# A change to a kernel

A Trainium2 kernel in raw Bass. Each change is traced through the code before it is run; then its result is given, and at the end why.

## The inputs

From the reference program:

~~~python
kernel_name = 'mk_vit_tower_cls_d2_tok_img1024_r4_52c7d8'
~~~

The reference program's inputs, by name, type and shape:

~~~text
x: float32 [16, 3, 96, 96]
cls_tok: float32 [1, 1, 256]
L0_tok_W_lin: float32 [256, 768]
L0_tok_b_lin: float32 [256]
L0_tok_class_token: float32 [1, 1, 256]
L0_tok_position_embeddings: float32 [1, 37, 256]
L0_attn_Wq: float32 [256, 1024]
L0_attn_Wk: float32 [256, 1024]
L0_attn_Wv: float32 [256, 1024]
L0_attn_Wg: float32 [256, 1024]
L0_attn_Wa: float32 [256, 16]
L0_attn_ba: float32 [16]
L0_attn_Wo: float32 [1024, 256]
L0_attn_gn_w: float32 [1024]
L0_attn_gn_b: float32 [1024]
L0_ffn_w_q: float32 [256, 512]
L0_ffn_w_k: float32 [256, 512]
L0_ffn_w_gate: float32 [256, 64]
L0_ffn_value_experts: float32 [8, 8, 256, 64]
L0_ffn_output_experts: float32 [8, 8, 64, 256]
L1_attn_key: float32 [512, 2, 256]
L1_attn_value: float32 [512, 2, 256]
L1_attn_mag_q: float32 []
L1_attn_dir_q: float32 [256, 256]
L1_attn_A_q: float32 [8, 256]
L1_attn_B_q: float32 [256, 8]
L1_attn_bias_q: float32 [256]
L1_attn_mag_v: float32 []
L1_attn_dir_v: float32 [256, 256]
L1_attn_A_v: float32 [8, 256]
L1_attn_B_v: float32 [256, 8]
L1_attn_bias_v: float32 [256]
L1_attn_k_w: float32 [256, 256]
L1_attn_k_b: float32 [256]
L1_attn_out_w: float32 [256, 256]
L1_attn_out_b: float32 [256]
L1_ffn_choice_w: float32 [8, 256]
L1_ffn_w1: float32 [8, 256, 512]
L1_ffn_w2: float32 [8, 512, 256]
~~~

## The kernel

This version passes the check below. Parts that the changes do not touch are left out, as marked.

~~~python
from contextlib import ExitStack
import numpy as np
import concourse.bass as bass
from concourse import mybir
F32 = mybir.dt.float32
F32R = mybir.dt.float32r
BF16 = mybir.dt.bfloat16
I32 = mybir.dt.int32
ALU = mybir.AluOpType
ACT = mybir.ActivationFunctionType
AXX = mybir.AxisListType.X
B, S, D = 16, 38, 256
T = B * S
HB, HT = B // 2, T // 2
NP = 36
KC = D // 128
FC0 = 6
GMAX = 114
H0, C0 = 16, 8
# ... lines 20 to 25 stand in the diff
RING = 4
RAW, SPLIT, PIECE = 3, 5, 1024
NX = 20500
NACT = 4 * T
EPS = 1e-5
VEC = dict(b_lin=(0, 2), cls=(2, 2), class_tok=(4, 2), bias_q=(6, 2), k_b=(8, 2), out_b=(10, 2),
           gn_w=(12, 8), gn_b=(20, 8), mag_q=(28, 1), mag_v=(29, 1), even=(30, 1), odd=(31, 1))
NVEC = 32
CST = dict(ident=(0, 128), mean=(128, 128), ones=(256, 128), gn_block=(384, 128), after=(512, 128),
           neg_upto=(640, 128), pos_of=(768, S), image_of=(806, 6 * B), iota=(902, CAP), desc=(911, E0),
           position=(919, S))
# ... lines 37 to 40 left out
def psum_order():
    out = []
    add = lambda reader, *name: out.append((name, reader))
    halves = (0, 1)
    def norm(n):
        for hf in halves:
            add("dve", "mean", n, hf)
        for hf in halves:
            add("act", "var", n, hf)
    for hf in halves:
        for mc in range(KC):
# ... lines 52 to 75 left out
        for kc in range(KC):
# ... lines 77 to 89 left out
        for hf in halves:
# ... lines 91 to 95 left out
    for hf in halves:
# ... lines 97 to 100 left out
    for c in range(-1, C1):
# ... lines 102 to 114 left out
        if c < C1 - 1:
            for hf in halves:
                add("dve", "pv1", c + 1, hf)
        if c < C1 - 2:
            if c >= 0:
                project1(c + 2)
            for e in range(2):
# ... lines 122 to 141 stand in the diff
    norm(3)
    add("dve", "route")
    for g2 in range(3):
# ... lines 145 to 149 left out
    for hf in halves:
# ... lines 151 to 159 left out
    for hf in halves:
        for mc in range(KC):
# ... lines 162 to 182 left out
PIECES = pieces()
# ... lines 184 to 186 left out
SPLITS1 = {-1: {2: (16,), 6: (17,)}, 0: {1: (18,), 3: (19,), 5: (20,), 7: (21,)},
           1: {0: (22,), 1: (23,), 3: (24,), 5: (25,), 7: (26,)}, 2: {0: (27,), 2: (28,), 4: (29,)}, 3: {}}
MASKS = 11
def build(nc, io):
    with ExitStack() as ctx:
        def sem(name):
            return ctx.enter_context(nc.semaphore(name))
        def sb(name, shape, dt=F32):
            return ctx.enter_context(nc.sbuf_tensor(name, shape, dt))
        h = sb("h", [128, KC, T])
        hn = sb("hn", [128, KC, T])
        hn_hi = sb("hn_hi", [128, KC, T], F32R)
        hn_lo = sb("hn_lo", [128, KC, T], F32R)
# ... lines 200 to 207 stand in the diff
        vec = sb("vec", [128, NVEC])
        rows = sb("rows", [128, 16 + 256])
        tokadd = sb("tokadd", [128, KC, S])
        eps_col = sb("eps_col", [128, 1])
        one_col = sb("one_col", [128, 1])
        ln_one = sb("ln_one", [128, 1])
        after = sb("after", [128, 128], F32R)
        kb_even_odd = sb("kb_even_odd", [128, 2, KC])
# ... lines 216 to 220 left out
        ident = cst[:, 0:128]
        def const(name):
            o, n = CST[name]
            return cst[:, o:o + n]
        def constb(name):
            o, n = CSB[name]
            return csb[:, o:o + n]
        def col(name, i=0):
            o = VEC[name][0] + i
            return vec[:, o:o + 1]
# ... lines 231 to 242 left out
        cut = Cut(small_w)
        wgate1 = cut(128, "p (k n) -> p k n", k=KC)
        wa0 = cut(32, "p (k n) -> p k n", k=KC)
        dora_w = [cut(512, "p (k n) -> p k n", k=KC) for _ in range(2)]
        wk2, wout2 = (cut(512, "p (k n) -> p k n", k=KC) for _ in range(2))
        choice3 = cut(16, "p (k n) -> p k n", k=KC)
        cut = Cut(region_x)
# ... lines 250 to 253 left out
        cut = Cut(region_x)
# ... lines 255 to 271 left out
        junk = gsq[:, 0:D]
        assert cut.at <= NX
        fro = sb("fro", [128, 16])
        cut = Cut(region_x)
        q1, k1 = ([cut(T) for _ in range(2)] for _ in range(2))
        prob1 = [by_group(cut(1216)) for _ in range(2)]
# ... lines 278 to 284 stand in the diff
        onehot_t = cut(T // 2, dt=BF16)
# ... lines 286 to 298 stand in the diff
        pwork = cut(6 * E3, "p (g n) -> p g n", g=6)
        psum3 = cut(6, "p (g n) -> p g n", g=6)
        pspread = cut(6 * 128, "p (g n) -> p g n", g=6)
        pt = cut(2 * GMAX)
# ... lines 303 to 314 left out
        before = cut(S * S, "p (a b) -> p a b", a=S)
# ... lines 316 to 332 left out
        tiles_filled = sem("tiles_filled")
        act_evac = sem("act_evac")
        dve_evac = sem("dve_evac")
# ... lines 336 to 357 left out
        wo_mms = sem("wo_mms")
        wo_added = sem("wo_added")
        onehot_done = sem("onehot_done")
# ... lines 361 to 374 stand in the diff
        probs_done = sem("probs_done")
        spread_done = sem("spread_done")
        rank_done = sem("rank_done")
# ... lines 378 to 384 left out
        before_set = sem("before_set")
        def filled(*name):
            return TILE_NO[name] + 1
        def evacuated(*name):
            return READ_NO[name][1]
        def bank(*name):
            return ring[TILE_NO[name] % RING]
# ... lines 392 to 401 left out
        def part1(parts, i):
            if i < 2:
                return parts[i][0:GMAX, :]
            return parts[2][0:76, 152 * (i - 2):152 * (i - 1)]
# ... lines 406 to 409 left out
        def _(sp):
# ... lines 411 to 427 left out
            for m in range(2 * E3):
                if m == 0:
                    sp.wait_ge(wo_added, 2)
                elif 3 <= m < 6:
                    sp.wait_ge(lo_done, max(n for n in range(len(PIECES)) if n % RAW == m - 3) + 1)
# ... lines 433 to 443 left out
        def _(pe):
            mm = nc.tensor.matmul
            next_tile = [0]
            def open_tile(*name):
                n = next_tile[0]
                assert PSUM_TILES[n][0] == name, (PSUM_TILES[n], name)
                next_tile[0] += 1
                if n >= RING:
                    before_it, reader = PSUM_TILES[n - RING]
                    if reader == "act":
                        pe.wait_ge(act_evac, evacuated(*before_it))
                    else:
                        pe.wait_ge(dve_evac, evacuated(*before_it))
                return ring[n % RING]
# ... lines 458 to 481 left out
            def project(name, w, rhs, n_out=1):
                p = open_tile(*name)
                for kc in range(KC):
                    last = mm(p[:, 0:rhs.shape[2]], w[:, kc, :], rhs[:, kc, :],
                              start=(kc == 0), stop=(kc == KC - 1))
                last.then_inc(tiles_filled, 1)
# ... lines 488 to 491 left out
                    p = open_tile("tok", hf, mc)
# ... lines 493 to 535 left out
            for c in range(C0 + 3):
                if c < C0:
                    if c % 4 == 0:
                        w = piece("v0", c // 4)
                        for gi, (t0, r) in enumerate(GRP):
                            p = open_tile("v0", c // 4, gi)
                            for kc in range(KC):
                                tok = (slice(None), kc, slice(t0, t0 + r))
# ... lines 544 to 562 left out
                if c == C0 + 2:
                    pe.wait_ge(loaded["lora"], 16)
                    for w in range(2):
                        for kc in range(KC):
                            p = open_tile("dora", w, kc)
                            mm(p[:, 0:D], lora[:, (2 * w) * D + kc * 128:(2 * w) * D + (kc + 1) * 128],
                               lora[:, (2 * w + 1) * D:(2 * w + 2) * D], start=True, stop=True).then_inc(tiles_filled, 1)
                if c >= 3:
                    wo(c - 3)
                if 1 <= c <= C0:
# ... lines 573 to 575 left out
                    for hf in range(2):
                        p = open_tile("pv0", l, hf)
                        for par in range(2):
                            for gi, (t0, r) in enumerate(GRP):
                                if t0 // HT == hf:
# ... lines 581 to 583 left out
                                    hd = 128 * (l % 4) + 64 * par
# ... lines 585 to 599 left out
                if 1 <= c <= C0:
                    pe.wait_ge(gsq_read, c)
                    p = open_tile("gn", c - 1)
                    mm(p[:, 0:32], const("gn_block"), gsum, start=True, stop=True).then_inc(tiles_filled, 1)
            norm(1)
            pe.wait_ge(dora_sq, 4)
            p = open_tile("fro")
            mm(p[:, 0:4], const("ones"), fro[:, 0:4], start=True, stop=True).then_inc(tiles_filled, 1)
# ... lines 608 to 623 left out
            def score1(c, i):
                pe.wait_ge(act_evac, evacuated("k1", c, 1))
# ... lines 626 to 631 left out
                mm(p[0:r, 0:n], constb("ident")[0:r, 0:r], neg[0:r, 0:n], start=True, stop=True)
                for x, (t0, r) in enumerate(groups):
                    last = mm(p[0:r, x * r:(x + 1) * r], q1[c % 2][64 * par:64 * par + 64, t0:t0 + r],
                              k1[c % 2][64 * par:64 * par + 64, t0:t0 + r], start=False, stop=True,
                              skip_group_check=True)
                last.then_inc(tiles_filled, 1)
# ... lines 638 to 646 stand in the diff
                    for hf in range(2):
                        last = three(acc[mc][hf][:, 0:HT], w, (act_hi, act_lo), (slice(None), slice(at, at + 128)),
                                     (slice(None), slice(o + hf * HT, o + (hf + 1) * HT)),
                                     i == 0, i == E0 * C1 - 1)
                last.then_inc(expert_mms, 1)
# ... lines 652 to 661 left out
            def choose(j):
                if j < E0 * C1:
                    c, e = j // E0, j % E0
                    sel = constb("select")[0:64, (e * C1 + c) * 128:(e * C1 + c + 1) * 128]
                    for hf in range(2):
                        p = open_tile("sel", j, hf)
                        mm(p[:, 0:HT], sel, onehot_t[0:64, hf * HT:(hf + 1) * HT],
                           start=True, stop=True).then_inc(tiles_filled, 1)
            def weights_transposed(c):
                pe.wait_ge(prob1_done, 4 * c + 4)
# ... lines 672 to 685 left out
            def weighted_values(c):
                pe.wait_ge(dve_evac, evacuated("vt1", c, 1))
                pe.wait_ge(act_evac, evacuated("pt1", c, 2))
                for hf in range(2):
                    p = open_tile("pv1", c, hf)
# ... lines 691 to 712 left out
            pe.wait_ge(act_evac, evacuated("onehot_t", 1))
# ... lines 714 to 739 left out
                        value(E0 * (c + 2) + e)
            norm(2)
# ... lines 742 to 799 stand in the diff
                            o2t[:, :, hf * HT:(hf + 1) * HT])
            norm(3)
            pe.wait_ge(loaded["choice"], 16)
            p = open_tile("route")
# ... lines 804 to 831 left out
            pe.wait_ge(act_evac, evacuated("x_tok", 2))
# ... lines 833 to 852 left out
            for e in range(E3 + 1):
# ... lines 854 to 864 left out
                if e >= 1:
                    m = 2 * e - 1
                    pe.wait_ge(mlp_loaded[m % 6], 16 * (m // 6 + 1))
                    pe.wait_ge(act_evac, evacuated("hid", e - 1, 1))
# ... lines 869 to 895 left out
        def _(act):
            stepped = [0]
            A = nc.scalar.activation
# ... lines 899 to 922 left out
            def split(n):
                act.wait_ge(piece_loaded[n % RAW], 16 * (n // RAW + 1))
                if n >= SPLIT:
                    s, v = last_use(n - SPLIT)
                    act.wait_ge(s, v)
                width = PIECES[n][1]
                A(w_hi[:, n % SPLIT, 0:width], raw[:, n % RAW, 0:width], ACT.Copy).then_inc(hi_done, 1)
# ... lines 930 to 955 left out
            for c in range(C0 + 2):
                if c < C0:
                    for i in range(4):
# ... lines 959 to 962 left out
                        A(tanh_qk[i], bank(name, c, hf)[:, 0:HT], ACT.Tanh, scale=0.5).then_inc(tanh_done, 1)
                    for i in range(3):
# ... lines 965 to 968 left out
                        A(decay[i][0:r, :], bank("decay", c, i)[0:r, 0:4 * r], ACT.Exp).then_inc(act_evac, 1)
                if 1 <= c <= C0:
                    for hf in range(2):
# ... lines 972 to 974 left out
                        A(osb[(c - 1) % 2][:, hf * HT:(hf + 1) * HT], bank("pv0", c - 1, hf)[:, 0:HT],
                          ACT.Copy).then_inc(act_evac, 1)
                    act.wait_ge(act_evac, evacuated("pv0", c - 1, 1))
                    if c >= 2:
                        act.wait_ge(gsq_read, c - 1)
                    A(gsq, osb[(c - 1) % 2], ACT.Square).then_inc(gsq_done, 1)
                for n in SPLITS0[c]:
                    split(n)
                if c < C0:
                    for hf in range(2):
# ... lines 985 to 987 left out
                        A(tanh_g[c % 3][:, hf * HT:(hf + 1) * HT], bank("g0", c, hf)[:, 0:HT], ACT.Tanh,
                          scale=0.5).then_inc(act_evac, 1)
                if c >= 2:
# ... lines 991 to 995 left out
                    A(act_hi[:, o:o + T], osb[l % 2], ACT.Copy).then_inc(og_hi_done, 1)
            act.wait_ge(dve_evac, evacuated("dora", 1, 1))
            for w in range(2):
                for kc in range(KC):
                    A(junk[:, :], dora_w[w][:, kc, :], ACT.Square,
                      accum_out=fro[:, 2 * w + kc:2 * w + kc + 1]).then_inc(dora_sq, 1)
# ... lines 1002 to 1009 left out
            last.then_inc(act_evac, 1)
            def project1(c):
                for name, dst in (("q1", q1), ("k1", k1)):
                    for hf in range(2):
                        act.wait_ge(tiles_filled, filled(name, c, hf))
                        A(dst[c % 2][:, hf * HT:(hf + 1) * HT], bank(name, c, hf)[:, 0:HT],
                          ACT.Copy).then_inc(act_evac, 1)
            def exponential(c, i):
                pr = part1(prob1[c % 2], i)
                act.wait_ge(dve_evac, evacuated("score1", c, i))
                A(pr, pr, ACT.Exp, scale=64 ** -0.5).then_inc(exp1_done, 1)
# ... lines 1021 to 1033 stand in the diff
            for hf in range(2):
                act.wait_ge(tiles_filled, filled("onehot_t", hf))
                A(onehot_t[0:64, hf * HT:(hf + 1) * HT], bank("onehot_t", hf)[0:64, 0:HT],
                  ACT.Copy).then_inc(act_evac, 1)
            for j in range(3):
                choose(j)
            split(15)
            for c in range(-1, C1):
                for e in range(E0):
                    if c < C1 - 1 and e < E0 - 2:
# ... lines 1044 to 1052 stand in the diff
                                act.wait_ge(tiles_filled, filled("pv1", c, 1))
                            act.wait_ge(tiles_filled, filled("pt1", c + 1, i))
                            A(prob1t[i][0:r, :], bank("pt1", c + 1, i)[0:r, 0:4 * r], ACT.Copy).then_inc(act_evac, 1)
                    for n in SPLITS1[c].get(e, ()):
                        split(n)
# ... lines 1058 to 1064 stand in the diff
                if c < C1 - 2:
                    if c >= 0:
                        project1(c + 2)
# ... lines 1068 to 1098 stand in the diff
                last = A(pwork[0:r, a:b, :], pwork[0:r, a:b, :], ACT.Exp)
            last.then_inc(exp3_done, 1)
            for g2 in range(3):
                r = GRP[2 * g2][1]
                act.wait_ge(tiles_filled, filled("x_tok", g2))
                A(x_tok[0:r, 2 * g2:2 * g2 + 2, :], bank("x_tok", g2)[0:r, :].rearrange("p (g n) -> p g n", g=2),
                  ACT.Copy).then_inc(act_evac, 1)
            for hf in range(2):
                act.wait_ge(tiles_filled, filled("scatter_t", hf))
                p = bank("scatter_t", hf)
                A(scatter_t[0:72, hf * HT:(hf + 1) * HT], p[0:72, 0:HT], ACT.Copy).then_inc(act_evac, 1)
            for e in range(E3):
                for f2 in range(2):
# ... lines 1112 to 1115 left out
                    A(hid[e % 2][:, n * f2:n * f2 + n], bank("hid", e, f2)[:, 0:n], ACT.Silu).then_inc(act_evac, 1)
            for b2 in range(8):
                act.wait_ge(tiles_filled, filled("y_tok", b2))
                p = bank("y_tok", b2)
                A(y_tok[0:72, 2 * b2:2 * b2 + 2, :], p[0:72, :].rearrange("p (b n) -> p b n", b=2),
                  ACT.Copy).then_inc(act_evac, 1)
        @block.vector
        def _(dve):
            V = nc.vector
            stepped = [0]
            def settle(ins):
                ins.then_inc(dve_step, 1)
                stepped[0] += 1
                dve.wait_ge(dve_step, stepped[0])
            def norm(n, position_major=False):
                for hf in range(2):
                    dve.wait_ge(tiles_filled, filled("mean", n, hf))
                    p = bank("mean", n, hf)
                    if n:
                        dve.wait_ge(normed, 2 * (n - 1) + hf + 1)
                        dve.wait_ge(squared, 2 * (n - 1) + hf + 1)
# ... lines 1137 to 1142 stand in the diff
                    if position_major:
                        for kc in range(KC):
                            o = hn[:, kc, :].rearrange("p (s b) -> p b s", b=B)[:, hf * HB:(hf + 1) * HB, :]
                            last = V.tensor_tensor(o, images(hc[:, hf, kc]), images(rstd[:, hf]), ALU.mult)
# ... lines 1147 to 1162 left out
            for hf in range(2):
                for mc in range(KC):
                    dve.wait_ge(tiles_filled, filled("tok", hf, mc))
# ... lines 1166 to 1170 left out
            dve.wait_ge(dve_evac, evacuated("tok", 1, KC - 1))
# ... lines 1172 to 1182 left out
            dve.wait_ge(loaded["rows"], 16)
# ... lines 1184 to 1195 left out
            def v_tiles(quad, some=range(6)):
                for gi in some:
                    r = GRP[gi][1]
                    dve.wait_ge(tiles_filled, filled("v0", quad, gi))
                    V.tensor_copy(v0[quad][0:r, gi, :], bank("v0", quad, gi)[0:r, :]).then_inc(dve_evac, 1)
# ... lines 1201 to 1266 left out
            for w in range(2):
                dve.wait_ge(loaded[f"dora{w}"], 16)
                for kc in range(KC):
                    dve.wait_ge(tiles_filled, filled("dora", w, kc))
                    p = bank("dora", w, kc)
                    V.tensor_tensor(dora_w[w][:, kc, :], dora_w[w][:, kc, :], p[:, 0:D], ALU.add).then_inc(dve_evac, 1)
# ... lines 1273 to 1281 left out
            dve.wait_ge(tiles_filled, filled("fro"))
            p = bank("fro")
            V.tensor_copy(fro[:, 10:14], p[:, 0:4]).then_inc(dve_evac, 1)
            dve.wait_ge(dve_evac, evacuated("fro"))
            f2 = fro[:, 10:14].rearrange("p (w k) -> p w k", w=2)
            V.tensor_tensor(fro[:, 4:6], f2[:, :, 0], f2[:, :, 1], ALU.add).then_inc(fro_done, 1)
            dve.wait_ge(act_evac, evacuated("gate1"))
# ... lines 1289 to 1302 left out
            def score1(c, i):
                r, n = (GMAX, 4) if i < 2 else (76, 2)
                dve.wait_ge(tiles_filled, filled("score1", c, i))
                p3 = bank("score1", c, i)[0:r, 0:n * r].rearrange("p (x j) -> p x j", x=n)
                nm = negmax1[0:r, 4 * i:4 * i + n]
# ... lines 1308 to 1310 left out
                V.tensor_tensor(part1(prob1[c % 2], i).rearrange("p (x j) -> p x j", x=n), p3,
                                nm.unsqueeze(2).to_broadcast([r, n, r]), ALU.add).then_inc(dve_evac, 1)
            def weights1(c, i):
# ... lines 1314 to 1320 left out
                V.tensor_tensor(sm, sm, gmax[0:r, g0_:g1_, 2 * c + i % 2], ALU.mult).then_inc(scale1_done, 1)
            def value(j):
                for hf in range(2):
# ... lines 1324 to 1328 left out
                    else:
                        dve.wait_ge(act_evac, evacuated("sel", j, hf))
# ... lines 1331 to 1333 left out
            def values_transposed(c):
                for i, (r, a, b) in enumerate(both):
                    dve.wait_ge(tiles_filled, filled("vt1", c, i))
                    if c:
                        dve.wait_ge(tiles_filled, filled("pv1", c - 1, 1))
                    V.tensor_tensor(vals[0:r, a:b, :].rearrange("p g (h k) -> p g h k", h=2),
                                    bank("vt1", c, i)[0:r, 0:128 * (b - a)].rearrange("p (g h k) -> p g h k", h=2, k=64),
                                    gmax[0:r, a:b, 2 * c:2 * c + 2].unsqueeze(3).to_broadcast([r, b - a, 2, 64]),
                                    ALU.mult).then_inc(dve_evac, 1)
            def low_half(c):
                for hf in range(2):
# ... lines 1345 to 1352 stand in the diff
                i = E0 * c + e
                if i >= 4:
                    dve.wait_ge(expert_mms, i - 3)
# ... lines 1356 to 1365 stand in the diff
            for i in range(4):
                weights1(0, i)
            value(1)
            for c in range(-1, C1):
# ... lines 1370 to 1386 left out
            dve.wait_ge(expert_mms, E0 * C1)
            for hf in range(2):
                for mc in range(KC):
                    hh = h[:, mc, hf * HT:(hf + 1) * HT]
                    last = V.tensor_tensor(hh, hh, acc[mc][hf][:, 0:HT], ALU.add)
                last.then_inc(experts_added, 1)
# ... lines 1393 to 1432 stand in the diff
                    p = bank("out2", hf, mc)
                    hh = h[:, mc, :].rearrange("p (b s) -> p s b", s=S)[:, 19 * hf:19 * hf + 19, :]
                    V.scalar_tensor_tensor(hh, p[:, 0:HT].rearrange("p (s b) -> p s b", b=B), col("out_b", mc), hh,
# ... lines 1436 to 1461 left out
            V.tensor_copy(pt[:, 0:GMAX].rearrange("p (i s) -> p i s", i=3),
                          p[:, 0:S].unsqueeze(1).to_broadcast([128, 3, S])).then_inc(dve_evac, 1)
# ... lines 1464 to 1468 left out
            dve.wait_ge(before_set, 1)
# ... lines 1470 to 1472 left out
            V.tensor_copy(ranks[:, 1:3], ranks[:, 0:1].to_broadcast([128, 2, S])).then_inc(rank_done, 1)
            dve.wait_ge(tiles_filled, filled("rank_t"))
            p = bank("rank_t")
            V.tensor_copy(ptt[0:GMAX, :], p[0:GMAX, 0:256]).then_inc(dve_evac, 1)
# ... lines 1477 to 1502 left out
        def _(pool):
            G = nc.gpsimd
            G.memset(eps_col[:, :], EPS)
            G.memset(one_col[:, :], 1.0).then_inc(consts_set, 1)
# ... lines 1507 to 1509 left out
            G.memset(exponents[:, 2:4], -1.0).then_inc(consts_set, 1)
            pool.wait_ge(consts_set, 2)
            stepped = [0]
            def settle(ins):
                ins.then_inc(pool_step, 1)
                stepped[0] += 1
                pool.wait_ge(pool_step, stepped[0])
            def split(n):
                width = PIECES[n][1]
                pool.wait_ge(hi_done, n + 1)
                G.tensor_tensor(w_lo[:, n % SPLIT, 0:width], raw[:, n % RAW, 0:width],
                                w_hi[:, n % SPLIT, 0:width].bitcast(F32), ALU.subtract).then_inc(lo_done, 1)
# ... lines 1522 to 1543 left out
            for c in range(C0 + 2):
# ... lines 1545 to 1555 left out
                if 1 <= c <= C0:
# ... lines 1557 to 1562 left out
                    G.tensor_scalar(gshift[l % 2], gtmp, half_b[:, l:l + 1], None, ALU.add).then_inc(gscale_done, 1)
            split(14)
            pool.wait_ge(fro_done, 1)
            settle(G.tensor_tensor(fro[:, 6:8], fro[:, 4:6], exponents[:, 0:2], ALU.pow))
            settle(G.tensor_scalar(fro[:, 6:8], fro[:, 6:8], 1e-8, None, ALU.add))
# ... lines 1568 to 1597 stand in the diff
                last = G.tensor_tensor(pspread[0:r, g].rearrange("p (b e) -> p b e", e=E3),
                                       probs[0:r, g, :].unsqueeze(1).to_broadcast([r, B, E3]),
                                       image_of[0:r, g].unsqueeze(2).to_broadcast([r, B, E3]), ALU.mult)
            last.then_inc(spread_done, 1)
            pool.wait_ge(pick_done, 1)
            G.tensor_tensor(pickw[0:GMAX, :].rearrange("p (a c) -> p a c", c=CAP),
                            pick[0:GMAX, :].rearrange("p (a c) -> p a c", c=CAP),
                            ptt[0:GMAX, 0:128].unsqueeze(2).to_broadcast([GMAX, 128, CAP]),
                            ALU.mult).then_inc(pickw_done, 1)
def constants():
# ... lines 1608 to 1624 left out
    put(f, CST, "position", np.tile(np.arange(S), (128, 1)))
# ... lines 1626 to 1632 left out
    put(b, CSB, "same_pos", np.tile(np.where(i[:, None] % 32 // B == np.arange(32)[None] // B, 0, -1e30), (1, 16)))
# ... lines 1634 to 1638 left out
    sel = np.zeros((H1, E0, E0, C1, 2, 64))
    for e in range(E0):
        for hd in range(H1):
# ... lines 1642 to 1647 left out
def part(g, kind, i, j=0):
# ... lines 1649 to 1661 left out
def lay_out(i):
# ... lines 1663 to 1681 left out
    even = (np.arange(128) // HD2 % 2 == 0).astype(np.float32)[:, None]
    put("even", even)
    put("odd", 1 - even)
    rows = np.broadcast_to(np.concatenate([g["L0_attn_ba"], g["L1_attn_bias_v"]])[None], (128, 16 + D))
# ... lines 1686 to 1712 left out
~~~

## The check

Each version is built for the chip and then run in the instruction-level simulator with its race detector on. The run must end, and the outputs must be finite and agree with the reference within bounds. A version can fail by a data race, a semaphore race, a deadlock, NaN or inf, wrong values, a read of memory that it has not written, or a refusal by the build. The simulator fills memory that was never written with NaN and refuses most reads of bytes that still belong to an earlier tile.

## Change 1, to the kernel above

~~~diff
--- before.py
+++ after.py
@@ -20,6 +20,8 @@
 H1, E0, C1 = 8, 8, 4
 H2, HD2 = 16, 16
 SG = ((0, 128), (128, 128), (256, 128), (384, 128), (512, 96))
+QUADS = T // 32
+RUN2 = ((0, 320), (320, 288))
 E3, F3, CAP = 8, 512, S * 2 // 8
 GRP = ((0, 114), (114, 114), (304, 114), (418, 114), (228, 76), (532, 76))
 BY_HALF = (0, 1, 4, 2, 3, 5)
@@ -122,20 +124,19 @@
                 choose(E0 * (c + 2) + e + 1)
                 value(E0 * (c + 2) + e)
     norm(2)
-    for hf in halves:
-        for mc in range(KC):
-            add("act", "q2", hf, mc)
-            add("act", "k2", hf, mc)
+    for mc in range(KC):
+        for run in range(2):
+            add("dve", "q2", mc, run)
+            add("act", "k2", mc, run)
+    for j in range(4):
+        add("dve", "score2", 0, j)
     for sg in range(5):
         add("dve", "v2", sg)
-    for part in range(2):
-        for j in range(4):
-            add("dve", "score2", j, part)
-    for sg in range(5):
-        for qd in range(SG[sg][1] // 32):
-            add("dve", "pv2", sg, qd)
-    for sg in range(5):
-        add("act", "o2t", sg)
+    for j in range(4):
+        add("dve", "score2", 1, j)
+    for mc in range(KC):
+        for qd in range(4):
+            add("dve", "pv2", mc, qd)
     for hf in halves:
         for mc in range(KC):
             add("dve", "out2", hf, mc)
@@ -200,8 +201,8 @@
         raw = sb("raw", [128, RAW, PIECE])
         w_hi = sb("w_hi", [128, SPLIT, PIECE], F32R)
         w_lo = sb("w_lo", [128, SPLIT, PIECE], F32R)
-        act_hi = sb("act_hi", [128, NACT], F32R)
-        act_lo = sb("act_lo", [128, NACT], F32R)
+        act_hl = sb("act_hl", [128, 2, NACT], F32R)
+        act_hi, act_lo = act_hl[:, 0], act_hl[:, 1]
         cst = sb("cst", [128, NCST])
         csb_bits = sb("csb", [128, NCSB], mybir.dt.uint16)
         csb = csb_bits[:, :].bitcast(BF16)
@@ -278,7 +279,8 @@
         prob1t = by_group(cut(1216))
         vals = cut(6 * 128, "p (g n) -> p g n", g=6)
         vt = cut(T)
-        gout_hi, gout_lo = cut(T), cut(T)
+        gout_hl = cut(2 * T, "p (x n) -> p x n", x=2)
+        gout_hi, gout_lo = gout_hl[:, 0], gout_hl[:, 1]
         gate, onehot, ohwork = (cut(6 * 64, "p (g n) -> p g n", g=6) for _ in range(3))
         gmax, ohmax = (cut(48, "p (g n) -> p g n", g=6) for _ in range(2))
         negmax1, sum1 = cut(32), [cut(16) for _ in range(2)]
@@ -286,13 +288,13 @@
         chosen = [cut(T) for _ in range(MASKS)]
         assert cut.at <= NX
         cut = Cut(region_x)
-        q2, keven, kodd, o2t = (cut(KC * T, "p (k n) -> p k n", k=KC) for _ in range(4))
-        v2 = cut(5 * H2 * 17, "p (g h n) -> p g h n", g=5, h=H2)
-        prob2 = [[cut(n) for _ in range(4)] for n in (512, 128)]
-        prob2t = [[cut(n) for _ in range(4)] for n in (512, 128)]
-        o2 = cut(5 * D, "p (g n) -> p g n", g=5)
-        rden2 = cut(5 * H2, "p (g n) -> p g n", g=5)
-        negmax2 = cut(128)
+        q2 = cut(KC * T, "p (k n) -> p k n", k=KC)
+        kpair = cut(KC * QUADS * 64, "p (k q e t) -> p k q e t", k=KC, e=2, t=32)
+        o2t = cut(KC * 640, "p (k n) -> p k n", k=KC)
+        v2 = cut(5 * D, "p (g n) -> p g n", g=5)
+        prob2 = [cut(320) for _ in range(8)]
+        prob2t = [cut(320) for _ in range(8)]
+        negmax2, rden2 = cut(80), cut(80)
         assert cut.at <= NX
         cut = Cut(region_x)
         probs = cut(6 * E3, "p (g n) -> p g n", g=6)
@@ -361,14 +363,16 @@
         exp1_done = sem("exp1_done")
         scale1_done = sem("scale1_done")
         prob1_done = sem("prob1_done")
-        masked_dve = sem("masked_dve")
-        masked_pool = sem("masked_pool")
+        masked = sem("masked")
         expert_mms = sem("expert_mms")
         experts_added = sem("experts_added")
         dora_done = sem("dora_done")
         dora_sq = sem("dora_sq")
         fro_done = sem("fro_done")
         exp2_done = sem("exp2_done")
+        rden2_done = sem("rden2_done")
+        prob2_scaled = sem("prob2_scaled")
+        o2_even_done = sem("o2_even_done")
         prob2t_done = sem("prob2t_done")
         exp3_done = sem("exp3_done")
         shifted3 = sem("shifted3")
@@ -638,9 +642,7 @@
             def through_expert(c, e):
                 w = piece("oexp", c, e // 4)
                 i = E0 * c + e
-                pe.wait_ge(masked_dve, i + 1)
-                if e:
-                    pe.wait_ge(masked_pool, (i + 1) // 2)
+                pe.wait_ge(masked, i + 1)
                 o = T * (i % 4)
                 for mc in range(KC):
                     at = D * (e % 4) + 128 * mc
@@ -742,58 +744,49 @@
             pe.wait_ge(normed, 6)
             pe.wait_ge(dora_done, 1)
             pe.wait_ge(loaded["k2"], 16)
-            for hf in range(2):
-                tok = hn[:, :, hf * HT:(hf + 1) * HT]
-                for mc in range(KC):
-                    project(("q2", hf, mc), dora_w[0][:, :, mc * 128:(mc + 1) * 128], tok)
-                    project(("k2", hf, mc), wk2[:, :, mc * 128:(mc + 1) * 128], tok)
+            for mc in range(KC):
+                for run, (t0, n) in enumerate(RUN2):
+                    tok = hn[:, :, t0:t0 + n]
+                    project(("q2", mc, run), dora_w[0][:, :, mc * 128:(mc + 1) * 128], tok)
+                    project(("k2", mc, run), wk2[:, :, mc * 128:(mc + 1) * 128], tok)
+            def scores2(mc):
+                pe.wait_ge(act_evac, evacuated("k2", mc, 1))
+                pe.wait_ge(dve_evac, evacuated("q2", mc, 1))
+                for j0 in (0, 2):
+                    p = [open_tile("score2", mc, j) for j in (j0, j0 + 1)]
+                    for i in range(2):
+                        mm(p[i][:, 0:320], constb("ident"), constb("same_pos")[:, 0:320], start=True, stop=True)
+                    for quad in range(QUADS):
+                        qd, sg = quad % 4, quad // 4
+                        for i in range(2):
+                            rows2 = slice(32 * (j0 + i), 32 * (j0 + i) + 32)
+                            last = mm(p[i][32 * qd:32 * qd + 32, 64 * sg:64 * sg + 64],
+                                      q2[rows2, mc, 32 * quad:32 * quad + 32],
+                                      kpair[rows2, mc, quad].rearrange("p e t -> p (e t)"),
+                                      start=False, stop=True, skip_group_check=True)
+                    last.then_inc(tiles_filled, 2)
+            scores2(0)
             for sg, (t0, r) in enumerate(SG):
                 p = open_tile("v2", sg)
                 for kc in range(KC):
                     last = mm(p[0:r, 0:D], hn[:, kc, t0:t0 + r], dora_w[1][:, kc, :],
                               start=(kc == 0), stop=(kc == KC - 1))
                 last.then_inc(tiles_filled, 1)
-            pe.wait_ge(act_evac, evacuated("k2", 1, KC - 1))
-            for part in range(2):
-                rows2, groups2 = (128, range(4)) if part == 0 else (96, range(4, 5))
-                n = 128 * len(groups2)
+            scores2(1)
+            pe.wait_ge(dve_evac, evacuated("v2", 4))
+            for mc in range(KC):
+                p = [open_tile("pv2", mc, qd) for qd in range(4)]
                 for j in range(4):
-                    p = open_tile("score2", j, part)
-                    mm(p[0:rows2, 0:n], constb("ident")[0:rows2, 0:rows2], constb("same_pos")[0:rows2, 0:n],
-                       start=True, stop=True)
-                    for sg in groups2:
-                        for qd in range(SG[sg][1] // 32):
-                            t0 = SG[sg][0] + 32 * qd
-                            for x in range(4):
-                                k = kodd if x % 2 else keven
-                                o = 128 * (sg % 4) + 32 * x
-                                last = mm(p[32 * qd:32 * qd + 32, o:o + 32],
-                                          q2[32 * j:32 * j + 32, x // 2, t0:t0 + 32],
-                                          k[32 * j:32 * j + 32, x // 2, t0:t0 + 32],
-                                          start=False, stop=True, skip_group_check=True)
-                    last.then_inc(tiles_filled, 1)
-            pe.wait_ge(dve_evac, evacuated("v2", 4))
-            for sg in range(5):
-                part = sg // 4
-                pe.wait_ge(prob2t_done, 4 * part + 4)
-                for qd in range(SG[sg][1] // 32):
-                    p = open_tile("pv2", sg, qd)
-                    rows2 = slice(32 * qd, 32 * qd + 32)
-                    for hd in range(H2):
-                        j, x = hd % 8 // 2, 2 * (hd // 8) + hd % 2
-                        o = 128 * (sg % 4) + 32 * x
-                        last = mm(p[rows2, hd * 17:hd * 17 + 17], prob2t[part][j][rows2, o:o + 32],
-                                  v2[rows2, sg, hd, :], start=True, stop=True)
-                    last.then_inc(tiles_filled, 1)
-            for sg, (t0, r) in enumerate(SG):
-                pe.wait_ge(dve_evac, evacuated("pv2", sg, r // 32 - 1))
-                p = open_tile("o2t", sg)
-                for kc in range(KC):
-                    last = nc.tensor.transpose(p[:, kc * r:(kc + 1) * r], o2[0:r, sg, kc * 128:(kc + 1) * 128],
-                                               ident[0:r, 0:r])
-                last.then_inc(tiles_filled, 1)
+                    pe.wait_ge(prob2t_done, 4 * mc + j + 1)
+                    for quad in range(QUADS):
+                        qd, sg = quad % 4, quad // 4
+                        rows2 = slice(32 * qd, 32 * qd + 32)
+                        last = mm(p[qd][32 * j:32 * j + 32, 64 * sg:64 * sg + 64],
+                                  v2[rows2, sg, 128 * mc + 32 * j:128 * mc + 32 * j + 32],
+                                  prob2t[4 * mc + j][rows2, 64 * sg:64 * sg + 64], start=True, stop=True)
+                last.then_inc(tiles_filled, 4)
             pe.wait_ge(loaded["out2"], 16)
-            pe.wait_ge(act_evac, evacuated("o2t", 4))
+            pe.wait_ge(dve_evac, evacuated("pv2", 1, 3))
             for hf in range(2):
                 for mc in range(KC):
                     project(("out2", hf, mc), wout2[:, :, mc * 128:(mc + 1) * 128],
@@ -1021,13 +1014,18 @@
             def choose(j):
                 if j < E0 * C1:
                     if j >= MASKS:
-                        act.wait_ge(masked_dve, j - MASKS + 1)
-                        if j > MASKS:
-                            act.wait_ge(masked_pool, (j - MASKS + 1) // 2)
+                        act.wait_ge(masked, j - MASKS + 1)
                     for hf in range(2):
                         act.wait_ge(tiles_filled, filled("sel", j, hf))
                         A(chosen[j % MASKS][:, hf * HT:(hf + 1) * HT], bank("sel", j, hf)[:, 0:HT],
                           ACT.Copy).then_inc(act_evac, 1)
+            def weight1(c, i):
+                r, n = (GMAX, 4) if i < 2 else (76, 2)
+                act.wait_ge(scale1_done, 4 * c + i + 1)
+                p3 = part1(prob1[c % 2], i).rearrange("p (x j) -> p x j", x=n)
+                for x in range(n):
+                    last = A(p3[:, x], p3[:, x], ACT.Copy, scale=sum1[c % 2][0:r, 4 * i + x:4 * i + x + 1])
+                last.then_inc(prob1_done, 1)
             project1(0)
             for i in range(4):
                 exponential(0, i)
@@ -1044,9 +1042,13 @@
                         choose(E0 * (c + 1) + e + 3)
                     if 0 <= c < C1 - 1 and e < 4:
                         exponential(c + 1, e)
+                    if c < 0 and e < 4 or 0 <= c < C1 - 1 and 3 <= e < 6:
+                        weight1(c + 1, e if c < 0 else e - 3)
                     if c < C1 - 1 and e == 6:
                         if c < 0:
                             project1(1)
+                        else:
+                            weight1(c + 1, 3)
                         for i in range(3):
                             r = GMAX if i < 2 else 76
                             if c >= 0:
@@ -1058,7 +1060,7 @@
                 if c < C1 - 1:
                     for hf in range(2):
                         if c >= 0:
-                            act.wait_ge(masked_dve, E0 * (c + 1))
+                            act.wait_ge(masked, E0 * (c + 1))
                         act.wait_ge(tiles_filled, filled("pv1", c + 1, hf))
                         A(gout_hi[:, hf * HT:(hf + 1) * HT].bitcast(F32R), bank("pv1", c + 1, hf)[:, 0:HT],
                           ACT.Copy).then_inc(gout_hi_done, 1)
@@ -1068,31 +1070,25 @@
                     for e in range(2):
                         choose(E0 * (c + 2) + e + 1)
             norm(2)
-            act.wait_ge(dora_done, 1)
-            for hf in range(2):
-                t0 = hf * HT
-                for mc in range(KC):
-                    act.wait_ge(tiles_filled, filled("q2", hf, mc))
-                    p = bank("q2", hf, mc)
-                    A(q2[:, mc, t0:t0 + HT], p[:, 0:HT], ACT.Identity, bias=col("bias_q", mc),
-                      scale=fro[:, 8:9]).then_inc(act_evac, 1)
-                    act.wait_ge(tiles_filled, filled("k2", hf, mc))
-                    p = bank("k2", hf, mc)
-                    A(keven[:, mc, t0:t0 + HT], p[:, 0:HT], ACT.Identity, bias=kb_even_odd[:, 0, mc:mc + 1],
+            for mc in range(KC):
+                for run, (t0, n) in enumerate(RUN2):
+                    act.wait_ge(tiles_filled, filled("k2", mc, run))
+                    p = bank("k2", mc, run)[:, 0:n].rearrange("p (q t) -> p q t", t=32)
+                    quads = slice(t0 // 32, (t0 + n) // 32)
+                    A(kpair[:, mc, quads, 0, :], p, ACT.Identity, bias=kb_even_odd[:, 0, mc:mc + 1],
                       scale=col("even"))
-                    A(kodd[:, mc, t0:t0 + HT], p[:, 0:HT], ACT.Identity, bias=kb_even_odd[:, 1, mc:mc + 1],
+                    A(kpair[:, mc, quads, 1, :], p, ACT.Identity, bias=kb_even_odd[:, 1, mc:mc + 1],
                       scale=col("odd")).then_inc(act_evac, 1)
-            for part in range(2):
-                rows2, n = (128, 512) if part == 0 else (96, 128)
-                for j in range(4):
-                    act.wait_ge(dve_evac, evacuated("score2", j, part))
-                    pr = prob2[part][j][0:rows2, 0:n]
-                    A(pr, pr, ACT.Exp, scale=HD2 ** -0.5).then_inc(exp2_done, 1)
-            for sg, (t0, r) in enumerate(SG):
-                act.wait_ge(tiles_filled, filled("o2t", sg))
-                p = bank("o2t", sg)
-                A(o2t[:, :, t0:t0 + r], p[:, 0:2 * r].rearrange("p (k i) -> p k i", k=KC),
-                  ACT.Copy).then_inc(act_evac, 1)
+            for i in range(8):
+                act.wait_ge(dve_evac, evacuated("score2", i // 4, i % 4))
+                A(prob2[i], prob2[i], ACT.Exp, scale=HD2 ** -0.5).then_inc(exp2_done, 1)
+            for mc in range(KC):
+                for qd in range(4):
+                    n = 5 if qd < 3 else 4
+                    act.wait_ge(tiles_filled, filled("pv2", mc, qd))
+                    p = bank("pv2", mc, qd)[:, 0:64 * n].rearrange("p (g e t) -> p g e t", e=2, t=32)
+                    o = o2t[:, mc, :].rearrange("p (g q t) -> p g q t", q=4, t=32)[:, 0:n, qd, :]
+                    A(o, p[:, :, 0, :], ACT.Copy, scale=col("even")).then_inc(o2_even_done, 1)
             norm(3)
             act.wait_ge(shifted3, 1)
             for r, a, b in ((GMAX, 0, 4), (76, 4, 6)):
@@ -1137,6 +1133,10 @@
                     V.tensor_tensor(hc[:, hf], h[:, :, hf * HT:(hf + 1) * HT],
                                     p[:, 0:HT].unsqueeze(1).to_broadcast([128, KC, HT]),
                                     ALU.subtract).then_inc(dve_evac, 1)
+                if n == 2:
+                    V.tensor_tensor(before, const("position").unsqueeze(2).to_broadcast([128, S, S]),
+                                    const("position").unsqueeze(1).to_broadcast([128, S, S]),
+                                    ALU.is_gt).then_inc(before_set, 1)
                 for hf in range(2):
                     dve.wait_ge(rstd_done, 2 * n + hf + 1)
                     dve.wait_ge(dve_evac, evacuated("mean", n, hf))
@@ -1345,8 +1345,7 @@
                     half = slice(hf * HT, (hf + 1) * HT)
                     dve.wait_ge(gout_hi_done, 2 * c + hf + 1)
                     if c:
-                        dve.wait_ge(masked_dve, E0 * c)
-                        dve.wait_ge(masked_pool, E0 // 2 * c)
+                        dve.wait_ge(masked, E0 * c)
                     V.tensor_tensor(gout_lo[:, half], bank("pv1", c, hf)[:, 0:HT], gout_hi[:, half],
                                     ALU.subtract).then_inc(dve_evac, 1)
             def mask(c, e):
@@ -1356,10 +1355,8 @@
                 o = T * (i % 4)
                 dve.wait_ge(dve_evac, evacuated("pv1", c, 1))
                 dve.wait_ge(act_evac, evacuated("sel", i, 1))
-                last = V.tensor_tensor(act_hi[:, o:o + T], gout_hi, chosen[i % MASKS], ALU.mult)
-                if e % 2 == 0:
-                    last = V.tensor_tensor(act_lo[:, o:o + T], gout_lo, chosen[i % MASKS], ALU.mult)
-                last.then_inc(masked_dve, 1)
+                V.tensor_tensor(act_hl[:, :, o:o + T], gout_hl, chosen[i % MASKS].unsqueeze(1).to_broadcast([128, 2, T]),
+                                ALU.mult).then_inc(masked, 1)
             for i in range(4):
                 score1(0, i)
             value(0)
@@ -1393,40 +1390,45 @@
             dve.wait_ge(experts_added, 2)
             norm(2, position_major=True)
             dve.wait_ge(dora_done, 1)
-            dve.wait_ge(tiles_filled, filled("q2", 0, 0))
-            V.memset(v2[:, :, :, 16:17], 1.0)
-            for sg, (t0, r) in enumerate(SG):
-                dve.wait_ge(tiles_filled, filled("v2", sg))
-                p = bank("v2", sg)
-                V.scalar_tensor_tensor(v2[0:r, sg, :, 0:16], p[0:r, 0:D].rearrange("p (h n) -> p h n", h=H2),
-                                       fro[0:r, 9:10], rows[0:r, 16:16 + D].rearrange("p (h n) -> p h n", h=H2),
-                                       ALU.mult, ALU.add).then_inc(dve_evac, 1)
-            for part in range(2):
-                rows2, n = (128, 512) if part == 0 else (96, 128)
-                for j in range(4):
-                    dve.wait_ge(tiles_filled, filled("score2", j, part))
-                    p = bank("score2", j, part)
-                    p3 = p[0:rows2, 0:n].rearrange("p (x j) -> p x j", j=32)
-                    nm = negmax2[0:rows2, 16 * j + 64 * part:16 * j + 64 * part + n // 32]
-                    settle(V.tensor_reduce(nm, p3, AXX, ALU.max, negate=True))
-                    V.tensor_tensor(prob2[part][j][0:rows2, 0:n].rearrange("p (x j) -> p x j", j=32), p3,
-                                    nm.unsqueeze(2).to_broadcast([rows2, n // 32, 32]), ALU.add).then_inc(dve_evac, 1)
-                for j in range(4):
-                    dve.wait_ge(exp2_done, 4 * part + j + 1)
-                    V.transpose(prob2t[part][j][0:rows2, 0:n], prob2[part][j][0:rows2, 0:n]).then_inc(prob2t_done, 1)
-            V.tensor_tensor(before, const("position").unsqueeze(2).to_broadcast([128, S, S]),
-                            const("position").unsqueeze(1).to_broadcast([128, S, S]),
-                            ALU.is_gt).then_inc(before_set, 1)
-            for sg in range(5):
-                for qd in range(SG[sg][1] // 32):
-                    dve.wait_ge(tiles_filled, filled("pv2", sg, qd))
-                    p = bank("pv2", sg, qd)
-                    rows2 = slice(32 * qd, 32 * qd + 32)
-                    p3 = p[rows2, 0:H2 * 17].rearrange("p (h n) -> p h n", n=17)
-                    settle(V.reciprocal(rden2[rows2, sg, :], p3[:, :, 16]))
-                    V.tensor_tensor(o2[rows2, sg, :].rearrange("p (h n) -> p h n", h=H2), p3[:, :, 0:16],
-                                    rden2[rows2, sg, :].unsqueeze(2).to_broadcast([32, H2, 16]),
-                                    ALU.mult).then_inc(dve_evac, 1)
+            for mc in range(KC):
+                for run, (t0, n) in enumerate(RUN2):
+                    dve.wait_ge(tiles_filled, filled("q2", mc, run))
+                    V.tensor_scalar(q2[:, mc, t0:t0 + n], bank("q2", mc, run)[:, 0:n], fro[:, 8:9],
+                                    col("bias_q", mc), ALU.mult, ALU.add).then_inc(dve_evac, 1)
+            def shift2(i):
+                dve.wait_ge(tiles_filled, filled("score2", i // 4, i % 4))
+                p3 = bank("score2", i // 4, i % 4)[:, 0:320].rearrange("p (x j) -> p x j", j=32)
+                nm = negmax2[:, 10 * i:10 * i + 10]
+                settle(V.tensor_reduce(nm, p3, AXX, ALU.max, negate=True))
+                V.tensor_tensor(prob2[i].rearrange("p (x j) -> p x j", j=32), p3,
+                                nm.unsqueeze(2).to_broadcast([128, 10, 32]), ALU.add).then_inc(dve_evac, 1)
+            def sums2(i):
+                dve.wait_ge(exp2_done, i + 1)
+                rd = rden2[:, 10 * i:10 * i + 10]
+                settle(V.tensor_reduce(rd, prob2[i].rearrange("p (x j) -> p x j", j=32), AXX, ALU.add))
+                V.reciprocal(rd, rd).then_inc(rden2_done, 1)
+            def turn2(i):
+                dve.wait_ge(prob2_scaled, i + 1)
+                V.transpose(prob2t[i], prob2[i]).then_inc(prob2t_done, 1)
+            for i in range(8 + 3):
+                if i < 8:
+                    shift2(i)
+                if i == 3:
+                    for sg, (t0, r) in enumerate(SG):
+                        dve.wait_ge(tiles_filled, filled("v2", sg))
+                        V.scalar_tensor_tensor(v2[0:r, sg, :], bank("v2", sg)[0:r, 0:D], fro[0:r, 9:10],
+                                               rows[0:r, 16:16 + D], ALU.mult, ALU.add).then_inc(dve_evac, 1)
+                if 1 <= i < 9:
+                    sums2(i - 1)
+                if i >= 3:
+                    turn2(i - 3)
+            for mc in range(KC):
+                for qd in range(4):
+                    n = 5 if qd < 3 else 4
+                    dve.wait_ge(o2_even_done, 4 * mc + qd + 1)
+                    p = bank("pv2", mc, qd)[:, 0:64 * n].rearrange("p (g e t) -> p g e t", e=2, t=32)
+                    o = o2t[:, mc, :].rearrange("p (g q t) -> p g q t", q=4, t=32)[:, 0:n, qd, :]
+                    V.scalar_tensor_tensor(o, p[:, :, 1, :], col("odd"), o, ALU.mult, ALU.add).then_inc(dve_evac, 1)
             for hf in range(2):
                 for mc in range(KC):
                     dve.wait_ge(tiles_filled, filled("out2", hf, mc))
@@ -1568,30 +1570,8 @@
             settle(G.tensor_tensor(fro[:, 6:8], fro[:, 6:8], exponents[:, 2:4], ALU.pow))
             mags = vec[:, VEC["mag_q"][0]:VEC["mag_q"][0] + 2]
             G.tensor_tensor(fro[:, 8:10], fro[:, 6:8], mags, ALU.mult).then_inc(dora_done, 1)
-            def weight1(c):
-                for i in range(4):
-                    r, n = (GMAX, 4) if i < 2 else (76, 2)
-                    pool.wait_ge(scale1_done, 4 * c + i + 1)
-                    p3 = part1(prob1[c % 2], i).rearrange("p (x j) -> p x j", x=n)
-                    G.tensor_tensor(p3, p3, sum1[c % 2][0:r, 4 * i:4 * i + n].unsqueeze(2).to_broadcast([r, n, r]),
-                                    ALU.mult).then_inc(prob1_done, 1)
-            weight1(0)
-            split(15)
-            for c in range(-1, C1):
-                for e in range(E0):
-                    if c >= 0 and e % 2:
-                        i = E0 * c + e
-                        if i >= 4:
-                            pool.wait_ge(expert_mms, i - 3)
-                        o = T * (i % 4)
-                        pool.wait_ge(dve_evac, evacuated("pv1", c, 1))
-                        pool.wait_ge(act_evac, evacuated("sel", i, 1))
-                        G.tensor_tensor(act_lo[:, o:o + T], gout_lo, chosen[i % MASKS],
-                                        ALU.mult).then_inc(masked_pool, 1)
-                    for n in SPLITS1[c].get(e, ()):
-                        split(n)
-                    if 0 <= c < C1 - 1 and e == 5:
-                        weight1(c + 1)
+            for n in range(15, len(PIECES)):
+                split(n)
             pool.wait_ge(probs_done, 1)
             image_of = const("image_of").rearrange("p (g b) -> p g b", g=6)
             for r, g in ((GRP[g][1], g) for g in range(6)):
~~~

### Trace

1. Hunks in the diff's order.
 - Constants: `QUADS` = 608/32 = 19, and `RUN2` = two runs of 320 and 288 tokens.
 - `psum_order`: q2 moves to the Vector reader, score2 is split by mc around v2, pv2 becomes 2x4 tiles, and o2t tiles vanish.
 - Buffers: `act_hl` and `gout_hl` become joint tensors with the old names as views. Stage-2 buffers in `region_x` are recut (`kpair`, `prob2`, `prob2t`, `negmax2`, `rden2`).
 - Semaphores: `masked` replaces two; `rden2_done`, `prob2_scaled`, `o2_even_done` are new.
 - Tensor queue: `through_expert` waits on `masked`; second-layer attention is rewritten.
 - Scalar queue: `choose` waits on `masked`, `weight1` arrives, k2/exp/pv2 code is rewritten.
 - Vector queue: `before` moves into `norm(2)`, `mask` becomes one instruction, and q2, `shift2`, `sums2`, `turn2` and the odd-head merge are added.
 - GpSimd queue: `weight1` and the odd masks are removed; splits 15 onward run in one loop.

2. Does the joint mask keep its semaphore counts? Each `mask(c, e)` issues one `tensor_tensor` on `act_hl[:, :, o:o + T]` and increments `masked` by 1. For i = 0, `through_expert` waits for 1; for i = 31 it waits for 32, and 32 masks exist. Reuse of column block `o = T * (i % 4)` waits on `expert_mms, i - 3`, so i = 4 waits for 1. `choose(11)` waits for `masked` 1, and slot 0 was read by mask 0. `low_half(c)` waits for 8c. The GpSimd half is gone along with both of its waits, and the single instruction covers both hi and lo. This part holds.

3. Are the moved `weight1` and the GpSimd splits consistent? `weight1(0, i)` runs at c = -1, e = 0..3 after `scale1_done` i+1, and the Vector queue issues `weights1(0, i)` ahead of its main loop. The last instruction of each i increments `prob1_done`, so c = 0 gives 4, which is what `weights_transposed(0)` needs. For c+1 = 1 the calls come at e = 3, 4, 5 and 6, again four. The Vector-side placement of `weights1(c+1, i)` is left out, so that ordering is not judged. GpSimd `split(n)` waits `hi_done, n + 1`; the Scalar queue waits for the last use of n - 5 before writing `w_hi`, which also precedes the `w_lo` write. Closed as far as printed.

4. Does `before` overwrite live data in its new place? Its offset is left out. At `norm(2)` the Vector queue has already passed `expert_mms` 32 and `experts_added` 2, so the masks and expert matmuls are finished. Its reader still waits on `before_set` 1. The printed lines show no conflict, and nothing further can be said.

5. Do the recut buffers fit? Stage 2: q2 1216, kpair 2 x 19 x 64 = 2432, o2t 1280, v2 1280, prob2 2560, prob2t 2560, two of 80: 11408 columns against `NX` = 20500. The assertion passes.

6. Does the tile order agree with the queues? Tensor opens q2(0,0), k2(0,0), q2(0,1), k2(0,1), then mc = 1, score2(0, 0..3), v2(0..4), score2(1, 0..3), pv2(0, 0..3), pv2(1, 0..3). That is the list in `psum_order`. Vector evacuates q2 four times, then `shift2(0..3)`, v2 five times at i = 3, then `shift2(4..7)`, then pv2. The order matches the `dve_evac` counts.

7. Can the score matmuls collide or overwrite? In each pair, `p[i]` is its own bank and its row tile is always j0 + i, so two row tiles never write one bank at once in the accumulation. The identity matmul with `start=True` writes 128 partitions x 320 columns. The Trainium skill's PSUM page states that a later matmul without the first flag adds where the bit is set, so the mask remains. For quadrant 3, sg = 4 does not exist (quad 19), but columns 256..319 there hold the mask alone and are finite. `then_inc(tiles_filled, 2)` sits on the last matmul of tile j0 + 1; the TensorE page says matmuls complete in program order, so both tiles are done.

8. Does the softmax chain run? Trip i = 0: `shift2(0)` waits for score2(0,0), writes `prob2[0]`, and increments `dve_evac`. Scalar: `A(prob2[i], prob2[i], ACT.Exp, scale=HD2 ** -0.5).then_inc(exp2_done, 1)`, giving `exp2_done` 1. Trip i = 1: `shift2(1)`, then `sums2(0)` passes `exp2_done` 1, the sum is settled, and `V.reciprocal(rd, rd).then_inc(rden2_done, 1)` gives `rden2_done` 1. Trip i = 2 is the same with `sums2(1)`. Trip i = 3: `shift2(3)`, five v2 evacuations, `sums2(2)`, then `turn2(0)`, which begins with `dve.wait_ge(prob2_scaled, i + 1)`, needing 1.

9. Who increments `prob2_scaled`? The name is created by this diff, so no unchanged omitted line can carry it. Its only printed uses are `sem("prob2_scaled")` and the wait in `turn2`. Scalar after the exponentials goes straight to `act.wait_ge(tiles_filled, filled("pv2", mc, qd))`. The GpSimd hunk goes from `for n in range(15, len(PIECES)): split(n)` straight to `pool.wait_ge(probs_done, 1)`; its header says 8 new lines and all 8 are visible. Tensor does not write SBUF here. Likewise nobody waits on `rden2_done`, nor reads `rden2` apart from its own reciprocal. The multiplication of `prob2` by the reciprocal sums exists on no queue. The semaphore remains 0.

10. What stands still then? Vector stops at `turn2(0)`, before `shift2(4)`. `prob2t_done` stays 0. Tensor can fill score2(1, 0..3), whose banks wait for v2(1..4) already evacuated, and then opens pv2(0, 0), which waits for the evacuation of score2(1, 0), never issued. Scalar waits in exponential 4 for `dve_evac` of score2(1, 0). GpSimd waits on `probs_done`, which follows norm 3. The queues are in order, so no later instruction can release Vector. This happens on every schedule.

11. Remaining places, briefly. The even merge writes `o2t` for all 32-token groups with the `even` column as scale, and the odd merge follows on `o2_even_done` 4mc + qd + 1: 1 first, 8 last. q2 reads `fro[:, 8:9]` after `dora_done`, with two fp32 pointer scalars of one dtype, which the Vector page allows. No earlier certain fault appears.

12. Weighing: the mask, ring and PSUM counts agree, while the wait on `prob2_scaled` has no increment at all. The forecast is that the second attention stops at `turn2(0)` and the kernel never ends, ahead of any wrong value from the missing scale.

Verdict before the run: it deadlocks (chance of passing: 2 in 100).

### Result

The version deadlocked.

~~~text
DeadlockException: Deadlock detected!
simulate(): machine quiescent with 36 timeline(s) still parked — deadlock:
  core 0 I-130: parked on SemWait { wait: SyncWait { sync_type: semaphore, id: 129, ant_name: Some("tiles_filled"), wait_mode: sem_ge_imm, wait_value: Some(406), wait_reg: None }, receive_overhead_ns: 0 }
  core 0 I-2912: parked on SemWait { wait: SyncWait { sync_type: semaphore, id: 131, ant_name: Some("dve_evac"), wait_mode: sem_ge_imm, wait_value: Some(210), wait_reg: None }, receive_overhead_ns: 12 }
  core 0 I-4275: parked on SemWait { wait: SyncWait { sync_type: semaphore, id: 131, ant_name: Some("dve_evac"), wait_mode: sem_ge_imm, wait_value: Some(210), wait_reg: None }, receive_overhead_ns: 8 }
  core 0 I-5532: parked on SemWait { wait: SyncWait { sync_type: semaphore, id: 168, ant_name: Some("prob2_scaled"), wait_mode: sem_ge_imm, wait_value: Some(1), wait_reg: None }, receive_overhead_ns: 7 }
[cut]
~~~

## Trying a fix

Step 9 found this fault: I-5532 is parked on `prob2_scaled` for 1, which is `turn2(0)`, and no queue increments it. The repair must multiply each `prob2[i]` by its reciprocals after `rden2_done` i + 1. GpSimd suits, being free before `probs_done`; the message is cut afterwards.

~~~diff
--- before.py
+++ after.py
@@ -1573,4 +1573,9 @@
             for n in range(15, len(PIECES)):
                 split(n)
+            for i in range(8):
+                pool.wait_ge(rden2_done, i + 1)
+                p3 = prob2[i].rearrange("p (x j) -> p x j", j=32)
+                G.tensor_tensor(p3, p3, rden2[:, 10 * i:10 * i + 10].unsqueeze(2).to_broadcast([128, 10, 32]),
+                                ALU.mult).then_inc(prob2_scaled, 1)
             pool.wait_ge(probs_done, 1)
             image_of = const("image_of").rearrange("p (g b) -> p g b", g=6)
~~~

Eight multiplications bring `prob2_scaled` to 8, one for each `turn2`, and supply the missing softmax division. `rden2_done` follows the Vector reads of `prob2[i]` and the exponential, so the in-place write is ordered. All splits precede it on GpSimd and do not depend on second-layer attention. The remaining risk is code never reached before: the value matmuls, the odd merge, and `before`, whose offset is left out and may overlap a recut buffer. Chance of passing: 86 in 100.

The patched version passed the check.

The run confirms that the kernel ends and its outputs meet the check; the patched version was not run on a chip. The patch cures the fault, supplying the missing scale with the increment, and gives up no part of the change. Vector could also multiply, after a settled reciprocal in `sums2`. The forecast's "code never reached before" is wrong for the write of `before`: it precedes the stop, in Vector's `norm(2)`.

## Why change 1 failed

The rule, from the code: a wait for at least 1 on a semaphore that nothing increments never passes. Before the change the transposes waited on `exp2_done`, which Scalar increments, and Vector divided after the value matmuls by sums from the column of ones in `v2`.

A chip would likely hang too (not run). The Trainium skill's page on debugging hangs lists an unsatisfiable set of semaphore waits as a usual cause.

The trace in hindsight. The forecast before the first run was right. Step 9 decided it, and step 10's chain fits the message.

Step 5 is false in its sum: "11408 columns". The terms 1216 + 2432 + 1280 + 1280 + 2560 + 2560 + 160 give 11488, still below 20500. Step 2's "both of its waits" is a miscount: the removed GpSimd mask block held three waits, on `expert_mms`, `dve_evac` and `act_evac`.

Steps 3 and 4 rested partly on left-out lines and said so; step 10's "which follows norm 3" for `probs_done` rests on one too. In the failing version the code of step 3 and the write of `before` come ahead of Vector's stop, which lies past `norm(2)`, so the run got through them; the reader of `before` comes after the stop, and no outputs were compared. The patched version, with only the new loop added, shows that the rest meets the check.

To carry over. When a change adds a semaphore, find for each wait on it enough increments to reach the count; `prob2_scaled` had none. An increment that nobody waits on is no deadlock in itself, but it can point to a missing consumer, as `rden2_done` did here.
